# A change to a kernel

A Trainium2 kernel in raw Bass. Each change is traced through the code before it is run; then its result is given, and at the end why.

## The inputs

From the reference program:

~~~python
kernel_name = 'mk_vit_tower_d2_tok_img768_r4_787efd'
~~~

The reference program's inputs, by name, type and shape:

~~~text
x: float32 [64, 64, 64, 3]
L0_tok_W: float32 [768, 192]
L0_tok_b: float32 [192]
L0_tok_pos_emb: float32 [16, 192]
L0_attn_W_qkv: float32 [192, 576]
L0_attn_b_qkv: float32 [576]
L0_ffn_phi: float32 [4, 256, 192]
L0_ffn_w1: float32 [4, 192, 768]
L0_ffn_b1: float32 [4, 768]
L0_ffn_w2: float32 [4, 768, 192]
L0_ffn_b2: float32 [4, 192]
L1_attn_qA: float32 [192, 48]
L1_attn_qB: float32 [48, 192]
L1_attn_kA: float32 [192, 48]
L1_attn_kB: float32 [48, 192]
L1_attn_vA: float32 [192, 48]
L1_attn_vB: float32 [48, 192]
L1_attn_o_w: float32 [192, 192]
L1_ffn_Wg: float32 [192, 4]
L1_ffn_bg: float32 [4]
L1_ffn_Wge: float32 [4, 192, 8]
L1_ffn_bge: float32 [4, 8]
L1_ffn_W1: float32 [32, 192, 768]
L1_ffn_b1: float32 [32, 768]
L1_ffn_W2: float32 [32, 768, 192]
L1_ffn_b2: float32 [32, 192]
~~~

## The kernel

This version passes the check below. Parts that the changes do not touch are left out, as marked.

~~~python
import numpy as np
import concourse.bass as bass
from concourse import mybir
from contextlib import ExitStack
F32 = mybir.dt.float32
BF16 = mybir.dt.bfloat16
U32 = mybir.dt.uint32
I32 = mybir.dt.int32
ACT = mybir.ActivationFunctionType
ALU = mybir.AluOpType
AX = mybir.AxisListType
P = 128
IMAGES, PATCHES, D = 64, 16, 192
TOKENS = IMAGES * PATCHES
TILES = TOKENS // P
TILE_IMAGES = P // PATCHES
KD, NKD = 96, 2
# ... lines 18 to 20 left out
SLOT_E, SLOTS, HID = 4, 256, 768
ALL_SLOTS = SLOT_E * SLOTS
SLOT_CHUNKS = ALL_SLOTS // P
HC = HID // P
HALF = HID // 2
PAIRS = ((0, 0), (0, 1), (0, 2), (1, 0), (1, 1), (2, 0))
PROWS = len(PAIRS) * PATCHES
BROWS = PROWS + 3
G1, E1 = 4, 8
EXPERTS = G1 * E1
TOPK = 4
MOE_TILES = (TOPK * TOKENS + EXPERTS * (P - 1)) // P
LANE_BITS = 7
class Chain:
    def __init__(self, eng, sem, base=0, turn=None):
        self.eng, self.sem, self.base, self.n, self.turn = eng, sem, base, 0, turn
    def after(self, ins):
        self.n += 1
        ins.then_inc(self.sem, 1)
        self.eng.wait_ge(self.sem, self.base + self.n)
        if self.turn is not None:
            self.eng.sem_inc(self.turn, 1)
class Scope(ExitStack):
# ... lines 44 to 47 left out
    def sb(self, name, shape, dt=F32):
        return self.enter_context(self.nc.sbuf_tensor(f"{self.stage}_{name}", shape, dt))
    def ps(self, name, shape, dt=F32):
        return self.enter_context(self.nc.psum_tensor(f"{self.stage}_{name}", shape, dt))
    def sem(self, name):
        sem = self.nc.alloc_semaphore(f"{self.stage}_{name}")
        Scope.ended.append(sem)
        return sem
# ... lines 56 to 62 left out
def embed(nc, g, xT, tokW, pos_rows, tok_b_rows):
    with Scope(nc, "emb") as s:
# ... lines 65 to 69 left out
        w_in = [s.sem(f"w_in{j}") for j in range(PATCH_CHUNKS)]
        rows_in, bias_ready, acc_ready, h_done = (s.sem(n) for n in ("rows_in", "bias_ready", "acc_ready", "h_done"))
        block = s.block()
        @block.sync
        def _(sp):
# ... lines 75 to 77 left out
            sp.dma_start(g.phi[:], g.d_phi).then_inc(g.phi_in, 16)
            sp.dma_start(g.w1[:], g.d_w1).then_inc(g.w1_in, 16)
        @block.scalar
        def _(act):
            act.dma_start(pos[:], pos_rows).then_inc(rows_in, 16)
            act.dma_start(tokb[:], tok_b_rows).then_inc(rows_in, 16)
            act.dma_start(g.ident[:], g.d_ident).then_inc(g.ident_in, 16)
            act.dma_start(g.w2[:], g.d_w2).then_inc(g.w2_in, 16)
        @block.tensor
        def _(pe):
            for j in range(PATCH_CHUNKS):
                pe.wait_ge(w_in[j], 32)
                for i in range(TILES):
                    mm = pe.matmul(acc[i][:, 0:D], x_sb[:, j, i * P:(i + 1) * P], w_sb[:, j, :],
                                   start=(j == 0), stop=(j == PATCH_CHUNKS - 1))
                    if j == PATCH_CHUNKS - 1:
                        mm.then_inc(acc_ready, 1)
        @block.vector
        def _(dve):
            dve.wait_ge(rows_in, 32)
            dve.tensor_tensor(pos[:], pos[:], tokb[:], ALU.add).then_inc(bias_ready, 1)
            dve.wait_ge(bias_ready, 1)
            for i in range(TILES):
                dve.wait_ge(acc_ready, i + 1)
                dve.tensor_tensor(g.h[:, i, :], acc[i][:, 0:D], pos[:], ALU.add).then_inc(h_done, 1)
            dve.wait_ge(h_done, TILES)
def layernorm(nc, g, stage, banks=None, loads=(), loaded=None):
    with Scope(nc, stage) as s:
# ... lines 106 to 108 left out
        psT = banks or [s.ps(f"psT{i}", [P, 512]) for i in range(TILES // 2)]
        stats_ready, mv_ready, step, var_ready, sd_ready, xn_ready, t_ready, xnT_done = (
            s.sem(n) for n in ("stats_ready", "mv_ready", "step", "var_ready", "sd_ready", "xn_ready", "t_ready", "xnT_done"))
        block = s.block()
        @block.sync
        def _(sp):
            for dst, src in loads:
                sp.dma_start(dst, src).then_inc(loaded, 16)
        @block.vector
        def _(dve):
            c = Chain(dve, step)
# ... lines 120 to 125 left out
            dve.tensor_scalar(ve[:], mv[:, :, 1], EPS, None, ALU.add).then_inc(var_ready, 1)
            dve.wait_ge(sd_ready, 1)
            c.after(dve.reciprocal(r[:], sd[:]))
            c.after(dve.tensor_tensor(t[:], r[:], r[:], ALU.mult))
            c.after(dve.tensor_tensor(t[:], t[:], ve[:], ALU.mult))
            c.after(dve.tensor_scalar(t[:], t[:], -0.5, 1.5, ALU.mult, ALU.add))
            c.after(dve.tensor_tensor(r[:], r[:], t[:], ALU.mult))
            c.after(dve.scalar_tensor_tensor(nmr[:], mv[:, :, 0], -1.0, r[:], ALU.mult, ALU.mult))
            for i in range(TILES):
                dve.tensor_scalar(g.xn[:, i, :], g.h[:, i, :], r[:, i:i + 1], nmr[:, i:i + 1],
                                  ALU.mult, ALU.add).then_inc(xn_ready, 1)
        @block.tensor
        def _(pe):
            pe.wait_ge(g.ident_in, 16)
            for i in range(TILES):
                pe.wait_ge(xn_ready, i + 1)
                for k in range(NKD):
                    at = (i % 2 * NKD + k) * P
                    tr = pe.transpose(psT[i // 2][0:KD, at:at + P], g.xn[:, i, k * KD:(k + 1) * KD], g.ident[:])
                tr.then_inc(t_ready, 1)
        @block.scalar
        def _(act):
            act.wait_ge(var_ready, 1)
            act.activation(sd[:], ve[:], ACT.Sqrt).then_inc(sd_ready, 1)
            for j in range(TILES // 2):
                act.wait_ge(t_ready, 2 * j + 2)
                for k in range(NKD):
                    src = psT[j][0:KD, :].rearrange("p (i k c) -> p i k c", i=2, k=NKD)[:, :, k, :]
                    dst = g.xnT[:, k, 2 * j * P:(2 * j + 2) * P].rearrange("p (i c) -> p i c", i=2)
                    act.activation(dst, src, ACT.Copy).then_inc(xnT_done, 1)
HEADS_U = 6
KEYS_DEEP = 3
class Attend:
    def __init__(self, s, g, units, scale, rows, heads_per_group):
        self.s, self.g, self.units, self.scale = s, g, units, scale
# ... lines 161 to 165 left out
        self.nmax, self.rsum, self.rinv = (s.sb(n, [P, 2, HEADS_U]) for n in ("nmax", "rsum", "rinv"))
        self.prob = s.sb("prob", [P, 2, HEADS_U, P])
        self.probT = s.sb("probT", [P, 2, HEADS_U, P])
        self.sc = [s.ps(f"sc{i}", [P, 2, 512]) for i in range(2)]
        self.pt = [s.ps(f"pt{i}", [P, 512]) for i in range(2)]
        self.av = [s.ps(f"av{i}", [P, 512]) for i in range(2)]
        (self.km_pool, self.km_dve, self.sc_ready, self.max_raw, self.max_ready, self.exp_done, self.rinv_ready,
         self.pt_ready, self.ptc_act, self.ptc_dve, self.av_ready, self.av_done) = (
            s.sem(n) for n in ("km_pool", "km_dve", "sc_ready", "max_raw", "max_ready", "exp_done", "rinv_ready",
                               "pt_ready", "ptc_act", "ptc_dve", "av_ready", "av_done"))
    def scores(self, pe, u, operands):
# ... lines 177 to 180 left out
        for b in range(2):
            q, k = operands(u, b)
            mm = pe.matmul(self.sc[u % 2][:, b, 0:3 * P], q, k, start=True, stop=True)
        mm.then_inc(self.sc_ready, 1)
    def transposes(self, pe, u):
# ... lines 186 to 188 left out
        for hd in range(HEADS_U):
            tr = pe.transpose(self.pt[hd // 4][:, (hd % 4) * P:(hd % 4 + 1) * P], self.prob[:, u % 2, hd, :], self.g.ident[:])
        tr.then_inc(self.pt_ready, 1)
# ... lines 192 to 196 left out
    def exps(self, act, u, heads):
# ... lines 198 to 202 left out
        for hd in heads:
            act.activation(self.prob[:, u % 2, hd, :], self.sc[u % 2][:, hd // 3, (hd % 3) * P:(hd % 3 + 1) * P], ACT.Exp,
                           bias=self.nmax[:, u % 2, hd:hd + 1], scale=self.scale,
                           accum_out=self.rsum[:, u % 2, hd:hd + 1]).then_inc(self.exp_done, 1)
    def leave_act(self, act, u):
# ... lines 208 to 210 left out
        act.activation(self.probT[:, u % 2, 0:4, :], self.pt[0][:].rearrange("p (h c) -> p h c", h=4), ACT.Copy
# ... lines 212 to 218 left out
    def maximum(self, dve, u):
# ... lines 220 to 223 left out
        dve.tensor_reduce(self.nmax[:, b, :].rearrange("p (a h) -> p a h", a=2),
                          self.sc[b][:, :, 0:3 * P].rearrange("p a (h c) -> p a h c", h=3), AX.X, ALU.max, negate=True
                          ).then_inc(self.max_raw, 1)
        dve.wait_ge(self.max_raw, u + 1)
        dve.tensor_scalar(self.nmax[:, b, :], self.nmax[:, b, :], self.scale, None, ALU.mult).then_inc(self.max_ready, 1)
    def inverse(self, dve, u):
        dve.wait_ge(self.exp_done, HEADS_U * (u + 1))
        dve.reciprocal(self.rinv[:, u % 2, :], self.rsum[:, u % 2, :]).then_inc(self.rinv_ready, 1)
        dve.wait_ge(self.rinv_ready, u + 1)
def attention0(nc, g, a):
    DH, GH = 16, 6
    KM = KD + TILE_IMAGES
    UNITS = 2 * TILES
    with Scope(nc, "at0") as s:
        w = s.sb("w", [KD, NKD, 3 * D])
        bias = s.sb("bias", [KD, 4])
# ... lines 240 to 242 left out
        w_in, qk_ready, qk_done, v_ready, v_done, step = (
            s.sem(n) for n in ("w_in", "qk_ready", "qk_done", "v_ready", "v_done", "step"))
        banks = [t.sc[0][:, 0], t.sc[0][:, 1], t.sc[1][:, 0], t.sc[1][:, 1], t.pt[0][:], t.pt[1][:], t.av[0][:], t.av[1][:]]
        loads = [(w[:], a["wqkv"]), (bias[:], a["bqk"]), (bv[:], a["bv_rows"]), (t.hm[:], a["head_mask0"])]
        loads += [(t.qT[KD:KM, b, :], a["mask_q"][0:TILE_IMAGES]) for b in range(2)]
        loads += [(t.kTm[KD:KM, b, :, :], a["mask_k"][0:TILE_IMAGES]) for b in range(KEYS_DEEP)]
        layernorm(nc, g, "ln0", banks[0:4], loads, w_in)
        block = s.block()
        def keys(eng, u, heads, sem):
# ... lines 252 to 254 left out
            for hd in heads:
                op = eng.tensor_scalar(t.kTm[0:KD, u % KEYS_DEEP, hd, :], t.kT[:, grp, i * P:(i + 1) * P],
                                       t.hm[:, hd:hd + 1], None, ALU.mult)
            op.then_inc(sem, 1)
        @block.tensor
        def _(pe):
            pe.wait_ge(w_in, 16 * len(loads))
            for n in range(8):
                part, half = n // 2, n % 2
                for k in range(NKD):
                    mm = pe.matmul(banks[n][0:KD, :], w[:, k, part * KD:(part + 1) * KD],
                                   g.xnT[:, k, half * 512:(half + 1) * 512], start=(k == 0), stop=(k == NKD - 1))
                mm.then_inc(qk_ready, 1)
            for i in range(TILES):
                pe.wait_ge(qk_done, i + 1)
                for k in range(NKD):
                    mm = pe.matmul(banks[i][:, 0:D], g.xnT[:, k, i * P:(i + 1) * P], w[:, k, 2 * D:3 * D],
                                   start=(k == 0), stop=(k == NKD - 1))
                mm.then_inc(v_ready, 1)
# ... lines 274 to 276 left out
            def values(u):
                i, grp = u // 2, u % 2
                t.wait_values(pe, u)
                for hd in range(GH):
                    at = (grp * GH + hd) * DH
                    mm = pe.matmul(t.av[u % 2][:, hd * DH:(hd + 1) * DH], t.probT[:, u % 2, hd, :], t.v[:, i, at:at + DH],
                                   start=True, stop=True)
                mm.then_inc(t.av_ready, 1)
# ... lines 285 to 296 left out
        def _(act):
            act.wait_ge(w_in, 16 * len(loads))
            for n in range(8):
# ... lines 300 to 302 left out
                act.activation(dst, banks[n][0:KD, :], ACT.Identity, bias=bias[:, part:part + 1]).then_inc(qk_done, 1)
# ... lines 304 to 317 left out
        def _(dve):
            c = Chain(dve, step)
            dve.wait_ge(w_in, 16 * len(loads))
            for i in range(TILES):
                dve.wait_ge(v_ready, i + 1)
                dve.tensor_tensor(t.v[:, i, :], banks[i][:, 0:D], bv[:], ALU.add).then_inc(v_done, 1)
            def finish(u):
# ... lines 325 to 327 left out
                dve.tensor_tensor(o[:, u % 2, :].rearrange("p (h d) -> p h d", h=GH),
                                  t.av[u % 2][:, 0:GH * DH].rearrange("p (h d) -> p h d", h=GH),
                                  t.rinv[:, u % 2, :].unsqueeze(2).to_broadcast([P, GH, DH]), ALU.mult).then_inc(t.av_done, 1)
                dve.wait_ge(t.av_done, u + 1)
                c.after(dve.tensor_tensor(hs, hs, o[:, u % 2, :], ALU.add))
# ... lines 333 to 347 left out
def attention1(nc, g, a):
    DH, GH, RANK = 32, 3, 48
    KM = KD + TILE_IMAGES + PATCHES
    UNITS = TILES
    with Scope(nc, "at1") as s:
        wa = s.sb("wa", [KD, NKD, 3, RANK])
        wb = s.sb("wb", [RANK, 3, D])
        wr = s.sb("wr", [RANK, 2, D])
        ow = s.sb("ow", [KD, NKD, D])
# ... lines 357 to 361 left out
        w_in, rot_ready, low_ready, low_done, qk_ready, cs_done, rope_done, v_ready, v_done, oT_ready, o_ready, prob_ready, step = (
            s.sem(n) for n in ("w_in", "rot_ready", "low_ready", "low_done", "qk_ready", "cs_done", "rope_done", "v_ready",
                               "v_done", "oT_ready", "o_ready", "prob_ready", "step"))
# ... lines 365 to 372 left out
        def keys(eng, u, heads, sem):
            if u >= KEYS_DEEP:
                eng.wait_ge(t.sc_ready, u - KEYS_DEEP + 1)
            for j in heads:
                op = eng.tensor_scalar(t.kTm[0:KD, u % KEYS_DEEP].rearrange("p (g h) c -> p g h c", g=2)[:, :, j, :],
                                       t.kT[:, :, u * P:(u + 1) * P], t.hm[:, j:j + 1], None, ALU.mult)
            op.then_inc(sem, 1)
        parts = [(x, grp, half) for x in range(2) for grp in range(2) for half in range(2)]
        @block.tensor
        def _(pe):
            pe.wait_ge(w_in, 16 * len(loads))
            for n in range(6):
                x, half = n // 2, n % 2
                for k in range(NKD):
                    mm = pe.matmul(banks[n][0:RANK, :], wa[:, k, x, :], g.xnT[:, k, half * 512:(half + 1) * 512],
                                   start=(k == 0), stop=(k == NKD - 1))
                mm.then_inc(low_ready, 1)
            pe.wait_ge(rot_ready, 4)
            for n, (x, grp, half) in enumerate(parts):
# ... lines 392 to 394 left out
                for r, m in enumerate((wb, wr)):
                    mm = pe.matmul(banks[2 * (n % 4) + r][0:KD, :], m[:, x, grp * KD:(grp + 1) * KD],
                                   low[:, x, half * 512:(half + 1) * 512], start=True, stop=True)
                mm.then_inc(qk_ready, 1)
# ... lines 399 to 403 left out
            def values(u):
                t.wait_values(pe, u)
                for hd in range(HEADS_U):
                    grp, j = hd // GH, hd % GH
                    mm = pe.matmul(t.av[u % 2][j * DH:(j + 1) * DH, grp * P:(grp + 1) * P], t.v[:, u, hd * DH:(hd + 1) * DH],
                                   t.probT[:, u % 2, hd, :], start=True, stop=True)
                mm.then_inc(t.av_ready, 1)
            def project(u):
                pe.wait_ge(oT_ready, u + 1)
                for k in range(NKD):
                    mm = pe.matmul(t.av[u % 2][:, 256:256 + D], oT[:, u % 2, k, :], ow[:, k, :],
                                   start=(k == 0), stop=(k == NKD - 1))
                mm.then_inc(o_ready, 1)
# ... lines 417 to 432 left out
        def _(act):
            for n in range(6):
                x, half = n // 2, n % 2
                act.wait_ge(low_ready, n + 1)
                act.activation(low[:, x, half * 512:(half + 1) * 512], banks[n][0:RANK, :], ACT.Copy).then_inc(low_done, 1)
            def leave_values(u):
# ... lines 439 to 441 left out
                act.activation(oT[:, u % 2, :, :], t.av[u % 2][0:KD, 0:2 * P].rearrange("p (g c) -> p g c", g=2), ACT.Copy
                               ).then_inc(oT_ready, 1)
            t.exps(act, 0, range(HEADS_U))
            for u in range(UNITS):
                if u >= 2:
                    leave_values(u - 2)
                if u + 1 < UNITS:
                    t.exps(act, u + 1, range(HEADS_U // 2))
                t.leave_act(act, u)
                if u + 1 < UNITS:
                    t.exps(act, u + 1, range(HEADS_U // 2, HEADS_U))
            leave_values(UNITS - 2)
            leave_values(UNITS - 1)
        @block.gpsimd
        def _(pool):
            pool.wait_ge(rope_done, len(parts))
            pool.wait_ge(w_in, 16 * len(loads))
            for u in range(UNITS):
                keys(pool, u, (0,), t.km_pool)
        @block.vector
        def _(dve):
            c = Chain(dve, step)
            dve.wait_ge(w_in, 16 * len(loads))
            for x in range(2):
                src = wb[:, x, :].rearrange("p (h r d) -> p h r d", h=HEADS_U, r=2)
                dst = wr[:, x, :].rearrange("p (h r d) -> p h r d", h=HEADS_U, r=2)
                dve.tensor_scalar(dst[:, :, 0, :], src[:, :, 1, :], -1.0, None, ALU.mult).then_inc(rot_ready, 1)
                dve.tensor_copy(dst[:, :, 1, :], src[:, :, 0, :]).then_inc(rot_ready, 1)
            for n, (x, grp, half) in enumerate(parts):
                dst = (t.qT[0:KD] if x == 0 else t.kT[:])[:, grp, half * 512:(half + 1) * 512]
                dve.wait_ge(qk_ready, n + 1)
                if n >= 2:
                    dve.wait_ge(rope_done, n - 1)
                dve.tensor_tensor(rope[:, n % 2, 0, :], banks[2 * (n % 4)][0:KD, :], cosT[:], ALU.mult).then_inc(cs_done, 1)
                dve.tensor_tensor(rope[:, n % 2, 1, :], banks[2 * (n % 4) + 1][0:KD, :], sinT[:], ALU.mult).then_inc(cs_done, 1)
                dve.wait_ge(cs_done, 2 * n + 2)
                dve.tensor_tensor(dst, rope[:, n % 2, 0, :], rope[:, n % 2, 1, :], ALU.add).then_inc(rope_done, 1)
            for i in range(TILES):
                dve.wait_ge(v_ready, i + 1)
                dve.tensor_copy(t.v[:, i, :], banks[i][:, 0:D]).then_inc(v_done, 1)
            def finish(u):
                dve.wait_ge(o_ready, u + 1)
                dve.tensor_tensor(g.h[:, u, :], g.h[:, u, :], t.av[u % 2][:, 256:256 + D], ALU.add).then_inc(t.av_done, 1)
            dve.wait_ge(rope_done, len(parts))
            for u in range(KEYS_DEEP):
                keys(dve, u, (1, 2), t.km_dve)
            t.maximum(dve, 0)
            t.maximum(dve, 1)
            for u in range(UNITS):
                if u + KEYS_DEEP < UNITS:
                    keys(dve, u + KEYS_DEEP, (1, 2), t.km_dve)
                t.inverse(dve, u)
                dve.tensor_tensor(t.prob[:, u % 2], t.prob[:, u % 2], t.rinv[:, u % 2, :].unsqueeze(2).to_broadcast([P, HEADS_U, P]),
                                  ALU.mult).then_inc(prob_ready, 1)
                if u + 2 < UNITS:
                    t.maximum(dve, u + 2)
                t.leave_dve(dve, u)
                if u >= 2:
                    finish(u - 2)
            finish(UNITS - 2)
            finish(UNITS - 1)
            dve.wait_ge(t.av_done, UNITS)
def slot_weights(nc, g, CT, Dn, zn):
# ... lines 505 to 596 stand in the diff
    with Scope(nc, "hid") as s:
        gp = s.sb("gp", [P, 2, 3, WIDE], BF16)
        rest = s.sb("rest", [P, 2, HID])
        b1f = s.sb("b1f", [P, 2, WIDE // P])
        bp = s.sb("bp", [P, 3, WIDE // P], BF16)
        gps = [s.ps(f"gps{i}", [P, 2, 512]) for i in range(4)]
        b_in, step, g_ready, one, rest1, two, three, b_done, g_out = (
            s.sem(n) for n in ("b_in", "step", "g_ready", "one", "rest1", "two", "three", "b_done", "g_out"))
        out_done = [s.sem(f"out_done{i}") for i in range(2)]
        block = s.block()
        steps = [(i, e) for i in range(TILES) for e in range(SLOT_E)]
        @block.sync
        def _(sp):
            sp.dma_start(b1f[:, 0, :], b1).then_inc(b_in, 16)
            for i in range(TILES):
                sp.wait_ge(three, SLOT_E * (i + 1))
                for k in range(3):
                    sp.dma_start(g_dram[k, i * P:(i + 1) * P, :], gp[:, i % 2, k, :]).then_inc(out_done[i % 2], 16)
            sp.wait_ge(b_done, 1)
            sp.dma_start(b_dram.rearrange("k (p c) -> p k c", p=P), bp[:]).then_inc(g_out, 16)
            sp.wait_ge(g_out, 16)
            for k in range(2):
                sp.wait_ge(out_done[k], 48 * TILES // 2)
        @block.tensor
        def _(pe):
            pe.wait_ge(g.w1_in, 16)
            for n, (i, e) in enumerate(steps):
                if n >= 4:
                    pe.wait_ge(rest1, n - 3)
                for half in range(2):
                    for k in range(NKD):
                        at = e * HID + half * HALF
                        mm = pe.matmul(gps[n % 4][:, half, 0:HALF], g.xnT[:, k, i * P:(i + 1) * P],
                                       g.w1[:, k, at:at + HALF], start=(k == 0), stop=(k == NKD - 1))
                mm.then_inc(g_ready, 1)
        def piece(buf, k, e):
            return gp[:, buf, k, e * HID:(e + 1) * HID].rearrange("p (a c) -> p a c", a=2)
        def halves(x):
            return x.rearrange("p (a c) -> p a c", a=2)
        @block.scalar
        def _(act):
            def second(n):
                i, e = steps[n]
                act.wait_ge(rest1, n + 1)
                act.activation(piece(i % 2, 1, e), halves(rest[:, n % 2, :]), ACT.Copy).then_inc(two, 1)
            for n, (i, e) in enumerate(steps):
                act.wait_ge(g_ready, n + 1)
                if i >= 2:
                    act.wait_ge(out_done[i % 2], 48 * (i // 2))
                act.activation(piece(i % 2, 0, e), gps[n % 4][:, :, 0:HALF], ACT.Copy).then_inc(one, 1)
                if n >= 1:
                    second(n - 1)
            second(len(steps) - 1)
        @block.vector
        def _(dve):
            c = Chain(dve, step)
            dve.wait_ge(b_in, 16)
            c.after(dve.tensor_copy(bp[:, 0, :], b1f[:, 0, :]))
            c.after(dve.tensor_tensor(b1f[:, 1, :], b1f[:, 0, :], bp[:, 0, :], ALU.subtract))
            c.after(dve.tensor_copy(bp[:, 1, :], b1f[:, 1, :]))
            dve.tensor_tensor(bp[:, 2, :], b1f[:, 1, :], bp[:, 1, :], ALU.subtract).then_inc(b_done, 1)
            def third(n):
                i, e = steps[n]
                dve.wait_ge(two, n + 1)
                dve.tensor_tensor(piece(i % 2, 2, e), halves(rest[:, n % 2, :]), piece(i % 2, 1, e), ALU.subtract).then_inc(three, 1)
            for n, (i, e) in enumerate(steps):
# ... lines 663 to 665 left out
                dve.tensor_tensor(halves(rest[:, n % 2, :]), gps[n % 4][:, :, 0:HALF], piece(i % 2, 0, e), ALU.subtract).then_inc(rest1, 1)
# ... lines 667 to 669 left out
def slot_experts(nc, g, CT, Dn, zn, b2_rows, g_dram, b_dram):
    TP = TILE_IMAGES // 2
    with Scope(nc, "sle") as s:
        G = s.sb("G", [BROWS, 2, SLOT_E * HID], BF16)
        dp = s.sb("dp", [P, 2, SLOT_CHUNKS, BROWS], BF16)
        rest = s.sb("rest", [P, 2, SLOT_CHUNKS, PATCHES])
        dT = s.sb("dT", [BROWS, 2, ALL_SLOTS], BF16)
        cw = s.sb("cw", [P, 2, SLOT_CHUNKS, 2 * PATCHES])
        H = s.sb("H", [P, 8, HID])
        U = s.sb("U", [P, HID])
        UT = s.sb("UT", [P, HC, SLOT_E, TILE_IMAGES, PATCHES])
        b2 = s.sb("b2", [P, SLOT_E, D])
        acc = s.sb("acc", [P, D])
        identb = s.sb("identb", [P, P], BF16)
        hp = [s.ps(f"hp{i}", [P, 2, 512]) for i in range(2)]
        up = s.ps("up", [P, 2, 512])
        dps = s.ps("dps", [P, 1024], BF16)
        tps = s.ps("tps", [P, 512])
        b_in, consts, identb_ready, turn, step, pstep, pieces_ready, cw_ready, dps_ready, dT_ready, hid_ready, gelu_done, mix_done, \
            u_ready, ut_ready, ut_done, y_ready, y_done = (s.sem(n) for n in (
                "b_in", "consts", "identb_ready", "turn", "step", "pstep", "pieces_ready", "cw_ready", "dps_ready", "dT_ready", "hid_ready",
                "gelu_done", "mix_done", "u_ready", "ut_ready", "ut_done", "y_ready", "y_done"))
        g_in = [s.sem(f"g_in{i}") for i in range(2)]
# ... lines 693 to 706 left out
        def _(sp):
# ... lines 708 to 710 left out
            def pair(r, prev, first, j, tile):
                for p in range(2):
# ... lines 713 to 716 left out
                    for k, copies in ((0, 3), (1, 2), (2, 1)):
                        src = g_dram[k, bass.ds(n * PATCHES, PATCHES), :]
                        for c in range(copies):
                            sp.dma_start(G[row:row + PATCHES, p, :], src).then_inc(g_in[p], 16)
                            row += PATCHES
            program(sp, pair)
        @block.gpsimd
        def _(pool):
# ... lines 725 to 727 left out
            def pieces(n, p, first, image):
# ... lines 729 to 732 left out
                q = PATCHES
                src = Dn[:, :, bass.ds(image * PATCHES, PATCHES)]
                d = dp[:, p]
                c.after(pool.tensor_copy(d[:, :, 0:q], src))
                c.after(pool.tensor_tensor(rest[:, p], src, d[:, :, 0:q], ALU.subtract))
                c.after(pool.tensor_copy(d[:, :, q:2 * q], rest[:, p]))
                c.after(pool.tensor_tensor(d[:, :, 2 * q:3 * q], rest[:, p], d[:, :, q:2 * q], ALU.subtract))
                c.after(pool.tensor_copy(d[:, :, 3 * q:5 * q], d[:, :, 0:2 * q]))
                pool.tensor_copy(d[:, :, 5 * q:6 * q], d[:, :, 0:q]).then_inc(pieces_ready, 1)
            def pair(r, prev, first, j, tile):
                for p in range(2):
# ... lines 744 to 748 left out
                    pool.tensor_copy(cw[:, p, :, p * PATCHES:(p + 1) * PATCHES], CT[:, :, bass.ds(n * PATCHES, PATCHES)]).then_inc(cw_ready, 1)
            program(pool, pair)
            pieces(IMAGES, 0, False, IMAGES - 1)
        @block.tensor
        def _(pe):
# ... lines 754 to 756 left out
            def transpose_pieces(n, p, chunks):
                if chunks[0] == 0:
                    pe.wait_ge(pieces_ready, n + 1)
                    pe.wait_ge(dT_ready, n)
                for c in chunks:
                    tr = pe.transpose(dps[0:BROWS, c * P:(c + 1) * P], dp[:, p, c, :], identb[:])
                if chunks[-1] == SLOT_CHUNKS - 1:
                    tr.then_inc(dps_ready, 1)
            def mix(n, p, r, grp, half):
                pe.wait_ge(gelu_done, 8 * n + 4 * grp + 4)
                if half == 0 and grp == 0:
                    pe.wait_ge(cw_ready, n + 1)
                if p == 0 and grp == 0 and not (isinstance(r, int) and r == 0):
                    pe.wait_ge(u_ready, 2 * r - 1 + half)
                for e in range(SLOT_E):
                    mm = pe.matmul(up[32 * e:32 * e + 32, half, 0:HALF], cw[:, p, 2 * e + grp, :],
                                   H[:, 4 * grp + e, half * HALF:(half + 1) * HALF],
                                   start=(p == 0 and grp == 0), stop=(p == 1 and grp == 1))
                mm.then_inc(mix_done, 1)
            def transpose_u(r, part):
                pe.wait_ge(u_ready, 2 * r + part + 1)
                pe.wait_ge(ut_done, 2 * r + part + 1)
                for c in range(3):
                    at = (3 * part + c) * P
                    tr = pe.transpose(tps[:, c * P:(c + 1) * P], U[:, at:at + P], g.ident[:])
                tr.then_inc(ut_ready, 1)
            def down(t):
                pe.wait_ge(ut_done, 2 * TP * (t + 1) + 1)
                for e in range(SLOT_E):
                    for c in range(HC):
                        mm = pe.matmul(tps[:, 0:D], UT[:, c, e, :, :], g.w2[:, e * HC + c, :],
                                       start=(e == 0 and c == 0), stop=(e == SLOT_E - 1 and c == HC - 1))
                mm.then_inc(y_ready, 1)
            def pair(r, prev, first, j, tile):
                for p in range(2):
                    n = 2 * r + p
                    start = first and p == 0
                    if start:
                        transpose_pieces(0, 0, range(SLOT_CHUNKS))
                    pe.wait_ge(dT_ready, n + 1)
                    pe.wait_ge(g_in[p], 96 * r + 96)
                    for q in range(SLOT_CHUNKS):
# ... lines 799 to 801 left out
                        for half in range(2):
                            at = (c // 2) * HID + half * HALF
                            mm = pe.matmul(hp[q % 2][:, half, 0:HALF], dT[:, p, c * P:(c + 1) * P],
                                           G[:, p, at:at + HALF], start=True, stop=True)
                        mm.then_inc(hid_ready, 1)
# ... lines 807 to 820 left out
            for grp, half in sum(BEFORE, []):
                mix(IMAGES - 1, 1, IMAGES // 2 - 1, grp, half)
            transpose_u(IMAGES // 2 - 1, 0)
            transpose_u(IMAGES // 2 - 1, 1)
            down(TILES - 1)
        @block.scalar
        def _(act):
            def pair(r, prev, first, j, tile):
                for p in range(2):
                    n = 2 * r + p
                    for q in range(SLOT_CHUNKS):
# ... lines 832 to 839 left out
        def _(dve):
            dve.tensor_copy(identb[:], g.ident[:]).then_inc(identb_ready, 1)
# ... lines 842 to 849 left out
            def leave_ut(r, part, j):
                dve.wait_ge(ut_ready, 2 * r + part + 1)
                dve.tensor_copy(UT[:, 3 * part:3 * part + 3, :, bass.ds(2 * j, 2), :],
                                tps[:, 0:3 * P].rearrange("p (c e o n) -> p c e o n", c=3, e=SLOT_E, n=PATCHES)).then_inc(ut_done, 1)
            def finish(t):
                c = Chain(dve, step, base=FIN * t)
                dve.wait_ge(y_ready, t + 1)
                ht = g.h[:, bass.ds(t, 1), :].rearrange("p o d -> p (o d)")
                dve.tensor_tensor(acc[:], tps[:, 0:D], ht, ALU.add).then_inc(y_done, 1)
                dve.wait_ge(y_done, t + 1)
                for e in range(SLOT_E):
                    op = dve.scalar_tensor_tensor(acc[:] if e < SLOT_E - 1 else ht, b2[:, e, :],
                                                  zn[:, bass.ds(t, 1), e:e + 1].rearrange("p o e -> p (o e)"),
                                                  acc[:], ALU.mult, ALU.add)
                    if e < SLOT_E - 1:
                        c.after(op)
                op.then_inc(step, 1)
# ... lines 867 to 882 left out
            for half in range(2):
                leave_u(IMAGES // 2 - 1, half)
            for part in range(2):
                leave_ut(IMAGES // 2 - 1, part, TP - 1)
            finish(TILES - 1)
            dve.wait_ge(step, FIN * TILES)
def soft_moe(nc, g, a):
    with Scope(nc, "smoe") as s:
        CT = s.sb("CT", [P, SLOT_CHUNKS, TOKENS])
        Dn = s.sb("Dn", [P, SLOT_CHUNKS, TOKENS])
        zn = s.sb("zn", [P, TILES, SLOT_E])
        g_dram = nc.dram_tensor("g_pieces", (3, TOKENS, SLOT_E * HID), BF16).ap()
        b_dram = nc.dram_tensor("b_pieces", (3, SLOT_E * HID), BF16).ap()
        slot_weights(nc, g, CT, Dn, zn)
        hidden_pieces(nc, g, a["b1"], g_dram, b_dram)
        slot_experts(nc, g, CT, Dn, zn, a["b2_rows"], g_dram, b_dram)
class Globals:
    pass
def route(nc, g, a, rt, xn_dram):
    SETS = TILES * G1 + TILES
    LOWEST = float(np.finfo(np.float32).min)
    with Scope(nc, "rte") as s:
        wg = s.sb("wg", [KD, NKD, G1 + EXPERTS])
# ... lines 906 to 918 left out
        lg = s.sb("lg", [P, TILES, G1 + EXPERTS])
# ... lines 920 to 928 left out
        both = s.sb("both", [P, SETS, E1])
# ... lines 930 to 936 left out
        ps_lg, ps_pos, ps_cnt, ps_row = (s.ps(n, [P, 512]) for n in ("ps_lg", "ps_pos", "ps_cnt", "ps_row"))
        val_ready, mask_ready = s.sem("val_ready"), s.sem("mask_ready")
        c_in, lg_ready, ones_ready, diff_ready, exp_ready, sel_ready, pos_ready, in_ready, step = (
            s.sem(n) for n in ("c_in", "lg_ready", "ones_ready", "diff_ready", "exp_ready", "sel_ready", "pos_ready",
                               "in_ready", "step"))
        xn_out, row_ready, owner_ready, owner_out, slot_done = (
            s.sem(n) for n in ("xn_out", "row_ready", "owner_ready", "owner_out", "slot_done"))
# ... lines 944 to 954 left out
        def _(pe):
            pe.wait_ge(c_in, 16 * len(loads))
            for i in range(TILES):
                for k in range(NKD):
                    mm = pe.matmul(ps_lg[:, i * 36:(i + 1) * 36], g.xnT[:, k, i * P:(i + 1) * P], wg[:, k, :],
                                   start=(k == 0), stop=(k == NKD - 1))
            mm.then_inc(lg_ready, 1)
# ... lines 962 to 967 left out
            pe.matmul(ps_cnt[0:1, P:P + MOE_TILES], owner[:], g.ident[:, 0:MOE_TILES], start=True, stop=True).then_inc(owner_out, 1)
            for n in range(TILES * TOPK):
                if n % (TILES * TOPK // 4) == 0:
                    pe.wait_ge(in_ready, 3 * (n // (TILES * TOPK // 4) + 1))
                mm = pe.matmul(ps_row[:, 0:2 * MOE_TILES], in_lane[:, n, :], row_in[:, n].rearrange("p a t -> p (a t)"), start=(n == 0), stop=(n == TILES * TOPK - 1))
            mm.then_inc(row_ready, 1)
        @block.scalar
        def _(act):
            act.wait_ge(diff_ready, 1)
            act.activation(ev[:], ev[:], ACT.Exp).then_inc(exp_ready, 1)
        @block.vector
        def _(dve):
            c = Chain(dve, step)
# ... lines 981 to 983 left out
            dve.wait_ge(lg_ready, 1)
            c.after(dve.tensor_tensor(lg[:], ps_lg[:, 0:TILES * 36].rearrange("p (i n) -> p i n", i=TILES),
                                      bg[:].unsqueeze(1).to_broadcast([P, TILES, 36]), ALU.add))
            GROUPS = TILES * G1
            dve.tensor_copy(val[:, GROUPS:, 0:G1], lg[:, :, 0:G1]).then_inc(val_ready, 1)
            dve.tensor_copy(val[:, 0:GROUPS].rearrange("p (i g) e -> p i (g e)", g=G1), lg[:, :, G1:]).then_inc(val_ready, 1)
            dve.wait_ge(val_ready, 2)
            wide = lambda x: x.unsqueeze(2).to_broadcast([P, SETS, E1])
            for n in range(2):
                c.after(dve.tensor_reduce(best[:, n], val[:], AX.X, ALU.max))
                c.after(dve.tensor_tensor(equal[:], val[:], wide(best[:, n]), ALU.is_equal))
                c.after(dve.tensor_tensor(equal[:], equal[:], order[:].unsqueeze(1).to_broadcast([P, SETS, E1]), ALU.mult))
                c.after(dve.tensor_reduce(top[:], equal[:], AX.X, ALU.max))
                c.after(dve.tensor_tensor(took[:, n], equal[:], wide(top[:]), ALU.is_equal))
                if n == 0:
                    c.after(dve.scalar_tensor_tensor(val[:], took[:, 0], LOWEST, val[:], ALU.mult, ALU.add))
            dve.tensor_tensor(ev[:], best[:, 1], best[:, 0], ALU.subtract).then_inc(diff_ready, 1)
            c.after(dve.tensor_tensor(both[:], took[:, 0], took[:, 1], ALU.add))
            groups = lambda x: x[:, GROUPS:, 0:G1].unsqueeze(3).to_broadcast([P, TILES, G1, E1])
            experts = lambda x: x[:, 0:GROUPS].rearrange("p (i g) e -> p i g e", g=G1)
            split = lambda x: x.rearrange("p i (g e) -> p i g e", g=G1)
            c.after(dve.tensor_tensor(split(sel[:]), experts(both), groups(both), ALU.mult))
            c.after(dve.memset(cum[:, 0, :], 0.0))
            for i in range(TILES):
                op = dve.tensor_tensor(cum[:, i + 1, :], cum[:, i, :], sel[:, i, :], ALU.add)
# ... lines 1009 to 1011 left out
            for k in range(TOPK):
                dve.tensor_tensor(split(mask[:, k]), experts(took[:, k % 2]), groups(took[:, k // 2]), ALU.mult).then_inc(mask_ready, 1)
            dve.wait_ge(exp_ready, 1)
            c.after(dve.tensor_scalar(share[:, 0], ev[:], 1.0, None, ALU.add))
            c.after(dve.reciprocal(share[:, 0], share[:, 0]))
            c.after(dve.tensor_tensor(share[:, 1], ev[:], share[:, 0], ALU.mult))
            for n in range(2):
                c.after(dve.tensor_tensor(part[:, n], took[:, n, GROUPS:, 0:G1].unsqueeze(1).to_broadcast([P, 2, TILES, G1]),
                                          share[:, :, 0:GROUPS].rearrange("p b (i g) -> p b i g", g=G1), ALU.mult))
            c.after(dve.tensor_reduce(gate[:].rearrange("p a b i -> p (a b i)"), part[:].rearrange("p a b i g -> p (a b i) g"), AX.X, ALU.add))
            for n in range(2):
                c.after(dve.tensor_tensor(rt.gate[:, :, 2 * n:2 * n + 2].rearrange("p i b -> p b i"), gate[:, n],
                                          share[:, n, GROUPS:].unsqueeze(1).to_broadcast([P, 2, TILES]), ALU.mult))
# ... lines 1025 to 1029 left out
            c.after(dve.tensor_tensor(over, cnt[:].unsqueeze(2).to_broadcast([P, EXPERTS, TILES]),
                                      steps[:].unsqueeze(1).to_broadcast([P, EXPERTS, TILES]), ALU.is_gt))
# ... lines 1032 to 1037 left out
            dve.tensor_reduce(owner[:], incl[:], AX.X, ALU.add).then_inc(owner_ready, 1)
# ... lines 1039 to 1050 left out
            for n in range(0, TILES * TOPK, quarter):
# ... lines 1052 to 1055 left out
                dve.tensor_tensor(row_in[:, at, 0], in_tile[:, at], wide(row_tile, MOE_TILES), ALU.mult).then_inc(in_ready, 1)
                dve.tensor_tensor(row_in[:, at, 1], in_tile[:, at], wide(row_lane, MOE_TILES), ALU.mult).then_inc(in_ready, 1)
# ... lines 1058 to 1068 left out
def expert_tiles(nc, g, a, rt, xn_dram, y_dram):
    DEEP = 3
    ROUNDS = MOE_TILES // DEEP
    with Scope(nc, "ext") as s:
# ... lines 1073 to 1083 left out
        xi_ready, yi_ready, xp_ready, xT_done, hid_ready, gelu_done, y_ready, y_done, consts, turn = (
            s.sem(n) for n in ("xi_ready", "yi_ready", "xp_ready", "xT_done", "hid_ready", "gelu_done", "y_ready",
                               "y_done", "consts", "turn"))
        w1_in, w2_in, x_in, y_out = ([s.sem(f"{n}{i}") for i in range(DEEP)] for n in ("w1_in", "w2_in", "x_in", "y_out"))
# ... lines 1088 to 1110 left out
        def _(pe):
            pe.wait_ge(consts, 2)
            def transpose_x(t, p, r):
# ... lines 1114 to 1116 left out
                for k in range(NKD):
                    tr = pe.transpose(xp[0:KD, k * P:(k + 1) * P], x[:, p, k * KD:(k + 1) * KD], g.ident[:])
                tr.then_inc(xp_ready, 1)
            def up(t, p, r, first):
# ... lines 1121 to 1124 left out
                for c in range(HC):
                    for k in range(NKD):
                        rows = KD + k
                        mm = pe.matmul(hp[p][:, c // 3, (c % 3) * P:(c % 3 + 1) * P], w1[0:rows, p, k, c * P:(c + 1) * P],
                                       xT[0:rows, p, k, :], start=(k == 0), stop=(k == NKD - 1))
                mm.then_inc(hid_ready, 1)
# ... lines 1131 to 1138 left out
            def tile(t, p, r, first, last):
                if first and p == 0:
                    transpose_x(0, 0, 0)
                if not (last and p == DEEP - 1):
                    transpose_x(t + 1, (p + 1) % DEEP, r + (p + 1) // DEEP)
                up(t, p, r, first)
                if not (first and p == 0):
                    down(t - 1, (p - 1) % DEEP, r + (p - 1) // DEEP)
# ... lines 1147 to 1157 left out
        def _(dve):
# ... lines 1159 to 1162 left out
            def leave_x(t, p, first):
# ... lines 1164 to 1166 left out
                dve.tensor_copy(xT[0:KD, p], xp[0:KD, 0:2 * P].rearrange("p (k c) -> p k c", k=NKD)).then_inc(xT_done, 1)
# ... lines 1168 to 1173 left out
            def tile(t, p, r, first, last):
                if first and p == 0:
                    for q in range(DEEP):
                        index(0, q, q)
                    leave_x(0, 0, True)
                if not (last and p == DEEP - 1):
                    leave_x(t + 1, (p + 1) % DEEP, first and p + 1 < DEEP)
                if not last:
                    dve.wait_ge(x_in[p], 16 * r + 16)
                    index(0, t + DEEP, p)
                if not (first and p == 0):
                    leave_y(t - 1, (p - 1) % DEEP, r + (p - 1) // DEEP, first)
# ... lines 1186 to 1202 left out
            def tile(t, p, r, first, last):
                if not last:
                    pool.wait_ge(xp_ready, t + 1)
                    gather(t + DEEP, p)
                if not (first and p == 0):
                    scatter(t - 1, (p - 1) % DEEP, r + (p - 1) // DEEP, first and p == 1)
# ... lines 1209 to 1215 left out
def combine(nc, g, rt, y_dram, out):
    with Scope(nc, "cmb") as s:
        rows = s.sb("rows", [P, TILES, TOPK, D])
        row_in = [s.sem(f"row_in{i}") for i in range(TILES)]
        h_step = [s.sem(f"h_step{i}") for i in range(TILES)]
# ... lines 1221 to 1229 left out
        def _(dve):
            for i in range(0, TILES, 2):
                dve.wait_ge(row_in[i], 16)
                dve.wait_ge(row_in[i + 1], 16)
                for k in range(TOPK):
                    for j in (i, i + 1):
                        if k > 0:
                            dve.wait_ge(h_step[j], k)
                        dve.scalar_tensor_tensor(g.h[:, j, :], rows[:, j, k, :], rt.gate[:, j, k:k + 1], g.h[:, j, :],
                                                 ALU.mult, ALU.add).then_inc(h_step[j], 1)
# ... lines 1240 to 1258 left out
def build(nc, a, out, upto=99, dump=None):
    Scope.ended = []
    with Scope(nc, "vit") as s:
# ... lines 1262 to 1264 left out
        g.xnT = s.sb("xnT", [KD, NKD, TOKENS])
        g.ident = s.sb("ident", [P, P])
        g.phi = s.sb("phi", [KD, NKD, ALL_SLOTS])
# ... lines 1268 to 1285 left out
        def _(sp):
            sp.dma_start(out.rearrange("(i p) d -> p i d", p=P), g.h[:]).then_inc(g.out_done, 16)
            sp.wait_ge(g.out_done, 16)
            for sem in (g.phi_in, g.w1_in, g.w2_in, g.ident_in):
                sp.wait_ge(sem, 16)
# ... lines 1291 to 1361 left out
~~~

## The check

Each version is built for the chip and then run in the instruction-level simulator with its race detector on. The run must end, and the outputs must be finite and agree with the reference within bounds. A version can fail by a data race, a semaphore race, a deadlock, NaN or inf, wrong values, a read of memory that it has not written, or a refusal by the build. The simulator fills memory that was never written with NaN and refuses most reads of bytes that still belong to an earlier tile. The race detector takes semaphore waits and drains, with what follows from them, as order. Queue order serves between TensorE's matmuls and transposes, except in the row-tile case below; on another engine it does not order a compute instruction's write after an earlier compute instruction's read, whatever the distance. It also counts as data races, when nothing orders them, two engines on one PSUM bank and 32-partition quadrant, reads included; two matmuls from different row tiles of one tiling mode into one bank and quadrant; and two Pool instructions in which different Q7 cores both read or both write the same 16 partitions, the cores being counted from each operand's start partition. A wait on an engine's compute instruction covers its earlier compute instructions. Most reads of SBUF or PSUM bytes last written under another tensor's name are refused, padding included.

## Change 1, to the kernel above

~~~diff
--- before.py
+++ after.py
@@ -505,92 +505,99 @@
     with Scope(nc, "slw") as s:
         nmax, zsum, rz = (s.sb(n, [P, 2]) for n in ("nmax", "zsum", "rz"))
         ze = s.sb("ze", [P, 2, SLOT_E])
-        ex = s.sb("ex", [P, 2, ALL_SLOTS])
-        dmax, dsum = (s.sb(n, [P, 2, IMAGES]) for n in ("dmax", "dsum"))
-        cl = s.ps("cl", [P, 2, 512])
-        dl = s.ps("dl", [P, 2, 2, 512])
+        lg, ex = (s.sb(n, [P, 2, ALL_SLOTS]) for n in ("lg", "ex"))
+        dmax, dsum = (s.sb(n, [P, 2, SLOT_CHUNKS, TILE_IMAGES]) for n in ("dmax", "dsum"))
+        cl = s.ps("cl", [P, 2, 2, 512])
+        dl = s.ps("dl", [P, 2, 512])
         tp = s.ps("tp", [P, 2, 512])
-        step, cl_ready, cmax_ready, cexp_ready, cw_ready, tp_ready, ct_done, dl_ready, dsub_ready, dexp_ready = (
-            s.sem(n) for n in ("step", "cl_ready", "cmax_ready", "cexp_ready", "cw_ready", "tp_ready", "ct_done",
-                               "dl_ready", "dsub_ready", "dexp_ready"))
+        step, cl_ready, lg_ready, cmax_ready, cexp_ready, rz_ready, cw_ready, tp_ready, ct_done, dl_ready, dsub_ready, dexp_ready = (
+            s.sem(n) for n in ("step", "cl_ready", "lg_ready", "cmax_ready", "cexp_ready", "rz_ready", "cw_ready", "tp_ready",
+                               "ct_done", "dl_ready", "dsub_ready", "dexp_ready"))
         block = s.block()
+        def chunks(bank):
+            return bank[:].rearrange("p a (c t) -> p (a c) t", c=SLOT_CHUNKS // 2)
+        def tile(x, i):
+            return x[:, :, i * P:(i + 1) * P]
         @block.tensor
         def _(pe):
             pe.wait_ge(g.phi_in, 16)
-            def combine_transposed(i):
-                pe.wait_ge(cw_ready, i + 1)
+            def transposed(bank, src, ready):
+                for c in range(SLOT_CHUNKS):
+                    tr = pe.transpose(chunks(bank)[:, c, :], src[:, c * P:(c + 1) * P], g.ident[:])
+                tr.then_inc(ready, 1)
+            for i in range(TILES + 1):
+                if i < TILES:
+                    if i >= 2:
+                        pe.wait_ge(lg_ready, i - 1)
+                    for half in range(2):
+                        for k in range(NKD):
+                            mm = pe.matmul(cl[:, i % 2, half, :], g.xnT[:, k, i * P:(i + 1) * P],
+                                           g.phi[:, k, half * 512:(half + 1) * 512], start=(k == 0), stop=(k == NKD - 1))
+                    mm.then_inc(cl_ready, 1)
                 if i >= 1:
-                    pe.wait_ge(ct_done, i)
-                for c in range(SLOT_CHUNKS):
-                    tr = pe.transpose(tp[:, c // 4, (c % 4) * P:(c % 4 + 1) * P], ex[:, i % 2, c * P:(c + 1) * P], g.ident[:])
-                tr.then_inc(tp_ready, 1)
-            for i in range(TILES):
-                if i >= 1:
-                    pe.wait_ge(cexp_ready, SLOT_E * i)
-                for half in range(2):
-                    for k in range(NKD):
-                        mm = pe.matmul(cl[:, half, :], g.xnT[:, k, i * P:(i + 1) * P], g.phi[:, k, half * 512:(half + 1) * 512],
-                                       start=(k == 0), stop=(k == NKD - 1))
-                mm.then_inc(cl_ready, 1)
-                if i >= 2:
-                    pe.wait_ge(dsub_ready, i - 1)
-                for half in range(2):
-                    for k in range(NKD):
-                        mm = pe.matmul(dl[:, i % 2, half, :], g.phi[:, k, i * P:(i + 1) * P], g.xnT[:, k, half * 512:(half + 1) * 512],
-                                       start=(k == 0), stop=(k == NKD - 1))
-                mm.then_inc(dl_ready, 1)
-                if i >= 1:
-                    combine_transposed(i - 1)
-            combine_transposed(TILES - 1)
+                    pe.wait_ge(lg_ready, i)
+                    if i >= 2:
+                        pe.wait_ge(dsub_ready, i - 1)
+                    transposed(dl, lg[:, (i - 1) % 2], dl_ready)
+                    pe.wait_ge(cw_ready, i)
+                    if i >= 2:
+                        pe.wait_ge(ct_done, i - 1)
+                    transposed(tp, ex[:, (i - 1) % 2], tp_ready)
         @block.scalar
         def _(act):
-            def leave(i):
-                act.wait_ge(tp_ready, i + 1)
-                act.activation(CT[:, :, i * P:(i + 1) * P], tp[:].rearrange("p a (c t) -> p (a c) t", c=4), ACT.Copy).then_inc(ct_done, 1)
-            for i in range(TILES):
-                act.wait_ge(cmax_ready, i + 1)
-                if i >= 2:
-                    act.wait_ge(tp_ready, i - 1)
-                for e in range(SLOT_E):
-                    act.activation(ex[:, i % 2, e * SLOTS:(e + 1) * SLOTS], cl[:, e // 2, (e % 2) * SLOTS:(e % 2 + 1) * SLOTS],
-                                   ACT.Exp, bias=nmax[:, i % 2:i % 2 + 1], accum_out=ze[:, i % 2, e:e + 1]).then_inc(cexp_ready, 1)
-                act.wait_ge(dsub_ready, i + 1)
-                act.activation(Dn[:, i, :], Dn[:, i, :], ACT.Exp).then_inc(dexp_ready, 1)
+            for i in range(TILES + 1):
+                b = i % 2
+                if i < TILES:
+                    act.wait_ge(cl_ready, i + 1)
+                    if i >= 2:
+                        act.wait_ge(dl_ready, i - 1)
+                    act.activation(lg[:, b, :].rearrange("p (a c) -> p a c", a=2), cl[:, b], ACT.Copy).then_inc(lg_ready, 1)
+                    act.wait_ge(cmax_ready, i + 1)
+                    if i >= 2:
+                        act.wait_ge(tp_ready, i - 1)
+                    for e in range(SLOT_E):
+                        act.activation(ex[:, b, e * SLOTS:(e + 1) * SLOTS], lg[:, b, e * SLOTS:(e + 1) * SLOTS],
+                                       ACT.Exp, bias=nmax[:, b:b + 1], accum_out=ze[:, b, e:e + 1]).then_inc(cexp_ready, 1)
                 if i >= 1:
-                    leave(i - 1)
-            leave(TILES - 1)
+                    act.wait_ge(dsub_ready, i)
+                    act.activation(tile(Dn, i - 1), tile(Dn, i - 1), ACT.Exp).then_inc(dexp_ready, 1)
+                if i < TILES:
+                    act.wait_ge(rz_ready, i + 1)
+                    act.activation(ex[:, b, :], ex[:, b, :], ACT.Copy, scale=rz[:, b:b + 1]).then_inc(cw_ready, 1)
+                if i >= 1:
+                    act.wait_ge(tp_ready, i)
+                    act.activation(tile(CT, i - 1), chunks(tp), ACT.Copy).then_inc(ct_done, 1)
         @block.vector
         def _(dve):
             c = Chain(dve, step)
             def by_image(x):
-                return x.rearrange("p (b n) -> p b n", n=PATCHES)
+                return x.rearrange("p c (b n) -> p c b n", n=PATCHES)
             def spread(x):
-                return x.unsqueeze(2).to_broadcast([P, IMAGES, PATCHES])
+                return x.unsqueeze(3).to_broadcast([P, SLOT_CHUNKS, TILE_IMAGES, PATCHES])
             def normalise(i):
+                d, total = by_image(tile(Dn, i)), dsum[:, i % 2]
+                dve.wait_ge(dexp_ready, i + 1)
+                c.after(dve.tensor_reduce(total, d, AX.X, ALU.add))
+                c.after(dve.reciprocal(total, total))
+                c.after(dve.tensor_tensor(d, d, spread(total), ALU.mult))
+            for i in range(TILES + 1):
                 b = i % 2
-                dve.wait_ge(dexp_ready, i + 1)
-                c.after(dve.tensor_reduce(dsum[:, b, :], by_image(Dn[:, i, :]), AX.X, ALU.add))
-                c.after(dve.reciprocal(dsum[:, b, :], dsum[:, b, :]))
-                c.after(dve.tensor_tensor(by_image(Dn[:, i, :]), by_image(Dn[:, i, :]), spread(dsum[:, b, :]), ALU.mult))
-            for i in range(TILES):
-                b = i % 2
-                dve.wait_ge(cl_ready, i + 1)
-                dve.tensor_reduce(nmax[:, b:b + 1], cl[:], AX.XY, ALU.max, negate=True).then_inc(cmax_ready, 1)
-                dve.wait_ge(dl_ready, i + 1)
-                for half in range(2):
-                    c.after(dve.tensor_reduce(dmax[:, b, 32 * half:32 * half + 32], by_image(dl[:, b, half, :]), AX.X, ALU.max))
-                for half in range(2):
-                    op = dve.tensor_tensor(by_image(Dn[:, i, half * 512:(half + 1) * 512]), by_image(dl[:, b, half, :]),
-                                           dmax[:, b, 32 * half:32 * half + 32].unsqueeze(2).to_broadcast([P, 32, PATCHES]),
-                                           ALU.subtract)
-                op.then_inc(dsub_ready, 1)
-                dve.wait_ge(cexp_ready, SLOT_E * (i + 1))
-                c.after(dve.tensor_reduce(zsum[:, b:b + 1], ze[:, b, :], AX.X, ALU.add))
-                c.after(dve.reciprocal(rz[:, b:b + 1], zsum[:, b:b + 1]))
-                c.after(dve.tensor_scalar(zn[:, i, :], ze[:, b, :], rz[:, b:b + 1], None, ALU.mult))
-                dve.tensor_scalar(ex[:, b, :], ex[:, b, :], rz[:, b:b + 1], None, ALU.mult).then_inc(cw_ready, 1)
+                if i < TILES:
+                    dve.wait_ge(lg_ready, i + 1)
+                    dve.tensor_reduce(nmax[:, b:b + 1], lg[:, b], AX.X, ALU.max, negate=True).then_inc(cmax_ready, 1)
                 if i >= 1:
-                    normalise(i - 1)
+                    dve.wait_ge(dl_ready, i)
+                    c.after(dve.tensor_reduce(dmax[:, 1 - b], by_image(chunks(dl)), AX.X, ALU.max))
+                    dve.tensor_tensor(by_image(tile(Dn, i - 1)), by_image(chunks(dl)), spread(dmax[:, 1 - b]), ALU.subtract
+                                      ).then_inc(dsub_ready, 1)
+                if i < TILES:
+                    dve.wait_ge(cexp_ready, SLOT_E * (i + 1))
+                    c.after(dve.tensor_reduce(zsum[:, b:b + 1], ze[:, b, :], AX.X, ALU.add))
+                    dve.reciprocal(rz[:, b:b + 1], zsum[:, b:b + 1]).then_inc(rz_ready, 1)
+                    dve.wait_ge(rz_ready, i + 1)
+                    c.after(dve.tensor_scalar(zn[:, i, :], ze[:, b, :], rz[:, b:b + 1], None, ALU.mult))
+                if i >= 2:
+                    normalise(i - 2)
             normalise(TILES - 1)
 def hidden_pieces(nc, g, b1, g_dram, b_dram):
     WIDE = SLOT_E * HID
~~~

### Trace

1. The hunks, in order, all in `slot_weights`:
   - SBUF: new `lg` [P, 2, 1024] beside `ex`; `dmax` and `dsum` become [P, 2, 8, 8].
   - PSUM: `cl` becomes [P, 2, 2, 512], `dl` becomes [P, 2, 512], `tp` is kept.
   - Semaphores: `lg_ready` and `rz_ready` are added.
   - Helpers: `chunks` and `tile` are new; `by_image` and `spread` gain a dimension.
   - PE: the second matmul, which produced `dl`, is replaced by transposes of `lg`; the loop runs to TILES + 1.
   - ACT: copies `cl` to `lg`, takes Exp from `lg`, scales `ex` by `rz`, and exponentiates `Dn` by token tile.
   - DVE: takes its maximum from `lg`, handles `dl` one tile late and normalises two tiles late.

2. PSUM space. `cl` holds 2·2·2 KiB = 4 banks, `dl` 2 and `tp` 2, which is exactly 8. Each matmul writes `cl[:, i % 2, half, :]`, 512 fp32 or one bank, with `start` at k = 0 for each bank. In SBUF, `lg` adds 8 KiB in a stage whose other printed large buffers are CT and Dn at 32 KiB each. The growth is small beside the later slot stage.

3. Shapes.
   - `chunks(dl)` maps [P,2,(4·128)] to [P,8,128]; strides 512 and 128 merge. Chunk c = 0..7 takes `src[:, c*128:...]`, so slot c·128+p lands on partition p.
   - `tile(Dn, i)` is [P,8,128] with chunk stride 1024. `by_image` makes it [P,8,8,16], and `spread` makes [P,8,8] into [P,8,8,16] with step 0.
   - Are three free dims legal in `tensor_tensor`? The routing stage uses `[P, TILES, G1, E1]` with a broadcast last dim whose first two strides (8 and 1 over 4) do not merge, so the builder takes that rank. `tensor_reduce` with three free dims stands in `maximum`.
   - Dn[p, c, token] keeps the meaning that `slot_experts` reads: slot chunk, then token. The old `Dn[:, i, :]` put slot chunk i in the same place.

4. Values. The old `dl` was phi.T @ xnT for a slot chunk. The new one is the transpose of xn @ phi, the same numbers. The max and sum over n = 16 patches still cover one image. `nmax` is the negated maximum over 1024 slots, by AX.X on [P,1024] in place of AX.XY on two banks. The `ze` sums come from Exp, before the scaling, as before.

5. First trips.
   - PE i = 0 writes cl[0], `cl_ready` 1.
   - ACT 0 waits 1, copies to lg[0], `lg_ready` 1, then waits `cmax_ready` 1.
   - DVE 0 waits `lg_ready` 1 and gives cmax 1, then waits `cexp_ready` 4.
   - ACT gives 4 and waits `rz_ready` 1; DVE gives it; ACT scales and gives `cw_ready` 1.
   - PE i = 1 writes cl[1], giving `cl_ready` 2, waits `lg_ready` 1, fills `dl`, `dl_ready` 1, waits `cw_ready` 1, fills `tp`, `tp_ready` 1.
   - ACT 1 needs cl 2, then cmax 2, then `dsub_ready` 1. DVE 1 gives cmax 2 before waiting `dl_ready` 1, then dsub 1, then waits cexp 8. ACT's exps precede its dsub wait, so neither blocks the other. ACT 1 ends with ct 1.

6. Middle trip i = 4. PE waits lg 3, gives cl 5, waits lg 4, dsub 3, gives dl 4, waits cw 4, ct 3, gives tp 4. ACT waits cl 5, dl 3, gives lg 5, waits cmax 5, tp 3, gives cexp 20, waits dsub 4, gives dexp 4, waits rz 5, gives cw 5, waits tp 4, gives ct 4. DVE waits lg 5, gives cmax 5, waits dl 4, gives dsub 4, waits cexp 20, gives rz 5, then `normalise(2)` waits dexp 3. Every awaited value comes from an earlier position.

7. Last trip i = 8. PE waits lg 8, dsub 7, gives dl 8, waits cw 8, ct 7, gives tp 8. ACT waits dsub 8, gives dexp 8, waits tp 8, gives ct 8. DVE waits dl 8, gives dsub 8, then `normalise(6)` and `normalise(7)` wait dexp 7 and 8. No cycle appears.

8. Is `lg[b]` overwritten early? Its tile i−2 readers are PE (closed by `dl_ready` ≥ i−1), DVE's maximum (ACT passed cmax i−1) and ACT's own exps. ACT queue order alone would not serve, but at i−2 ACT waited `rz_ready` i−1, which follows DVE's wait on cexp 4(i−1). Closed.

9. Same-engine read after write on ACT. Exp reads `lg` just copied: ACT waits cmax i+1, and DVE raised it after `lg_ready` i+1. The scaling Copy reads `ex` after `rz_ready` i+1, which follows all four exps. The Trainium skill asks for such a semaphore path, and both have one.

10. Reuse of `ex[b]`, `ze[b]`, `rz[b]`, `nmax[b]`.
    - `ex`: PE's read closes by tp i−1, which itself follows cw i−1.
    - `ze`: DVE's readers at i−2 end in `c.after`, before cmax i+1.
    - `rz`: DVE rewrites it after cexp 4(i+1). Those exps followed tp i−1, hence the scaling Copy of tile i−2.
    - `nmax`: DVE waited cexp 4(i−1) two trips earlier.

11. `dmax[1 - b]` has a write after DVE's own read, with no `c.after` on the subtraction. The subtraction at trip i is followed for i < 8 by the chained `zsum` reduce, whose wait covers earlier DVE work, so the rewrite at i+2 is ordered. At i = 8 nothing rewrites it. `dsum` is chained throughout.

12. PSUM banks. ACT reads cl[b] while PE writes cl[1−b], in different banks; PE returns to cl[b] after `lg_ready` i−1. DVE no longer reads `cl`. `dl` passes PE to DVE by `dl_ready` and back by `dsub_ready`, whose wait also covers the reduce. `tp` passes by `tp_ready` and `ct_done`. The Trainium skill counts any two engines on one bank and quadrant, and none meet here.

13. `Dn`: could ACT's Exp of one token tile meet DVE's normalise of another? The token ranges are disjoint but interleaved across chunks, so no byte is shared. Each tile goes dsub, Exp, dexp, normalise, all waited.

14. Is Copy with `scale=rz[:, b:b + 1]` legal? The Trainium skill's ScalarE page gives ACTIVATE a scale that may be a per-partition [128,1] operand whatever the function, fp32 here. It mentions special operand handling for Copy without detail, a small residue for the build. The operand is in SBUF and `rz` is written before the read.

15. Two extra semaphores and monotone waits: each semaphore has one incrementing engine. `rz_ready` is awaited by ACT and DVE, which is harmless.

16. Weighing: no fault was found. The riskiest access is ACT's rewrite of `lg[b]` after its own exps, closed by `act.wait_ge(rz_ready, i + 1)` two trips earlier, together with the `dl_ready` wait. The forecast is that the version passes, with the Copy scale operand as the chief remaining doubt.

Verdict before the run: it passes the check (chance of passing: 88 in 100).

### Result

The version passed the check.

## Why change 1 passed

A near version failed with a data race:

~~~text
PsumBankConflict: PSUM bank conflict (core 0): Activation READ(slw_cl) and the earlier DVE READ(slw_cl) both use PSUM bank 0, partitions 0-31, and nothing orders them: the earlier instruction is DVE instruction #224 and engine Activation is only synchronized with DVE instructions through #223.
Prior Instruction I-1746 : DVE TensorReduce wait:S[slw_cl_ready]>=1 out=[dt.float32@slw_nmax_set:[[2, 128], [1, 1]]] in=[dt.float32@slw_cl_set:[[2048, 128], [512, 2], [1, 512]]] op=AluOpType.max axis=AxisListType.XY negate=True  update:S[slw_cmax_ready]++1
[cut]
~~~

From that version to this one:

~~~diff
--- before.py
+++ after.py
@@ -530,5 +530,4 @@
                     if i >= 2:
                         pe.wait_ge(lg_ready, i - 1)
-                        pe.wait_ge(cexp_ready, SLOT_E * (i - 1))
                     for half in range(2):
                         for k in range(NKD):
@@ -558,5 +557,5 @@
                         act.wait_ge(tp_ready, i - 1)
                     for e in range(SLOT_E):
-                        act.activation(ex[:, b, e * SLOTS:(e + 1) * SLOTS], cl[:, b, e // 2, (e % 2) * SLOTS:(e % 2 + 1) * SLOTS],
+                        act.activation(ex[:, b, e * SLOTS:(e + 1) * SLOTS], lg[:, b, e * SLOTS:(e + 1) * SLOTS],
                                        ACT.Exp, bias=nmax[:, b:b + 1], accum_out=ze[:, b, e:e + 1]).then_inc(cexp_ready, 1)
                 if i >= 1:
@@ -585,6 +584,6 @@
                 b = i % 2
                 if i < TILES:
-                    dve.wait_ge(cl_ready, i + 1)
-                    dve.tensor_reduce(nmax[:, b:b + 1], cl[:, b], AX.XY, ALU.max, negate=True).then_inc(cmax_ready, 1)
+                    dve.wait_ge(lg_ready, i + 1)
+                    dve.tensor_reduce(nmax[:, b:b + 1], lg[:, b], AX.X, ALU.max, negate=True).then_inc(cmax_ready, 1)
                 if i >= 1:
                     dve.wait_ge(dl_ready, i)
~~~

The easiest place to break was `cl` in PSUM. ACT reads it in the Copy to `lg`, as soon as `cl_ready` allows, and the row maximum on DVE needs the same numbers. The near version let DVE reduce `cl[:, b]` after `dve.wait_ge(cl_ready, i + 1)`. ACT's Copy had the same condition, so nothing ordered the two reads. The message names both as READ(slw_cl) on PSUM bank 0, with DVE's TensorReduce #224 the prior one. The ACT side is likely the Copy, since the Exps wait on `cmax_ready`, which #224 raises.

The passing version has `dve.wait_ge(lg_ready, i + 1)` and reduces `lg[:, b]` in SBUF. The Exps read `lg` too, so ACT's Copy is the only reader of `cl`, and PE's `pe.wait_ge(lg_ready, i - 1)` is enough before refilling its two banks.

The rule is that two engines may not touch one bank and quadrant unordered, reads included. The message states it for the checker, and the Trainium skill's PSUM page measures it on trn2, ScalarE read with VectorE read included. Before the change DVE also read `cl`, but ACT's only reads were the Exps behind `act.wait_ge(cmax_ready, i + 1)`, which ordered them.

The trace in hindsight. The forecast was right. Step 12 decides it: "DVE no longer reads `cl`", with ACT the sole reader and PE returning after `lg_ready` i−1. That is the property the near version lacked.

Recounted: 4 + 2 + 2 banks make 8; `lg` adds 8 KiB; in trip 4 the waits are lg 3, lg 4, dsub 3, ct 3 and cexp 20, as step 6 has them.
Step 16 names the rewrite of `lg[b]` as the riskiest access, and its ordering does hold. The near run shows a closer danger in the bank that step 12 covers.
The pass settles for the build and simulator the doubt of step 14 about Copy with `scale=rz[:, b:b + 1]`; on a chip it is not run.

To carry over. When a change adds a second engine's read of a PSUM tile, check that some wait orders it against the first reader, since two unordered reads of one bank and quadrant conflict. Reading an SBUF copy behind the copy's own semaphore removes the meeting.
